# A change to a kernel

A Trainium2 kernel in raw Bass. Each change is traced through the code before it is run; then its result is given, and at the end why.

## The inputs

From the reference program:

~~~python
kernel_name = 'mk_conv_preact_d2_conv_nchw256_r2_dc9fe8'
~~~

The reference program's inputs, by name, type and shape:

~~~text
x: float32 [2, 128, 128, 128]
L0_conv_Wa: float32 [128, 128]
L0_conv_ba: float32 [128]
L0_conv_Wb: float32 [128, 128]
L0_conv_bb: float32 [128]
L0_conv_Wg: float32 [128, 128]
L0_conv_bg: float32 [128]
L0_conv_Wo: float32 [128, 128]
L0_conv_bo: float32 [128]
L1_conv_w_off: float32 [18, 128, 3, 3]
L1_conv_b_off: float32 [18]
L1_conv_w_def: float32 [128, 128, 3, 3]
~~~

## The kernel

This version passes the check below. Parts that the changes do not touch are left out, as marked.

~~~python
from contextlib import ExitStack
import concourse.bass as bass
from concourse import mybir
IMGS, CH, HH, WW = 2, 128, 128, 128
P = 128
GC = 4
GROUPS = IMGS * CH // GC
GPI = CH // GC
FG = GC * WW
TAPS, NOFF = 9, 18
REACH = 2
MARGIN = REACH + 1
BR, WC, UW = 8, 4, 64
HR = BR // 2
RPI, SIDES = HH // BR, WW // UW
BPI = RPI * SIDES
BANDS = IMGS * BPI
CENTERS = UW + 2
CW = CENTERS * HR
WINDOWS = -(-CENTERS // WC)
STEPS = WINDOWS - 1
WIN = WC * HR
SRC_R, SRC_C = BR + 2 * MARGIN, WC + 2 * REACH
NEAR_R = HR + 2 * REACH
COPIES = 2
WPIX = SRC_R * SRC_C
# ... lines 27 to 33 left out
BW = BR * UW
# ... lines 35 to 43 left out
F16 = mybir.dt.float16
# ... lines 45 to 49 left out
RAW_AT = 96
CONST_AT = RAW_AT + NOFF
BIAS_AT = CONST_AT + 2 + RAMPS
BIAS_PARTS = 3
SUM_ROWS = BIAS_AT + BIAS_PARTS
TROWS = 3
HALF = BW // 2
# ... lines 57 to 63 stand in the diff
W_STEPS = 16
FINAL_STEPS = 14
KROWS = CONE + CROWS
AXIS_ROWS = 32
OWN = 3 * TAPS
PIXEL_SCALE, WEIGHT_TOP = 128.0, 8192.0
DEF, OFF = 0, 1
def wait(eng, sem, n):
    if isinstance(n, int) and n <= 0:
        return
    eng.wait_ge(sem, n)
# ... lines 75 to 83 left out
def preact_conv_kernel(nc, x, Wa, ba, Wb, bb, Wg, bg, Wo, bo, w_off, b_off, w_def,
                       ident_d, group_mask_d, select_d, select_all_d, coords_d, out):
    with ExitStack() as ctx:
        def sb(name, shape, dt=F32):
            return ctx.enter_context(nc.sbuf_tensor(name, shape, dt))
        def sem(name):
            return ctx.enter_context(nc.semaphore(name))
# ... lines 91 to 95 left out
        pairs = [ctx.enter_context(nc.psum_tensor(f"pair{i}", [P, 2, 512], F32)) for i in range(2)]
        bank = [pairs[0][:, 0], pairs[0][:, 1], pairs[1][:, 0], pairs[1][:, 1]]
        bank += [ctx.enter_context(nc.psum_tensor(f"bank{i}", [P, 512], F32))[:]
                 for i in range(4, 8)]
        XR, BATCH = 8, 4
# ... lines 101 to 108 left out
        w_abg_hi, w_abg_lo = (abg_space[:, 3 * (i + 2) * P // 2:3 * (i + 3) * P // 2].bitcast(F16)
# ... lines 110 to 118 left out
        w_hi, w_lo = (sb(n, [P, TAPS, P], F16) for n in ("w_hi", "w_lo"))
        woff = sb("woff", [P, TAPS, 2 * 32], F16)
# ... lines 121 to 123 left out
        w_top_all, w_scale, unscale = (sb(n, [P, 2]) for n in ("w_top_all", "w_scale", "unscale"))
        select = sb("select", [SUM_ROWS, 2, P], F16)
        BR2 = XR // BATCH
        XA = 6
        weights = sb("weights", [P, 2, 2 * TAPS, CW])
        xg = (weights[:, 1].rearrange("p k c -> p (k c)")[:, 0:XR * FG]
# ... lines 130 to 137 left out
        ramps = z[:, 0].rearrange("p w r c -> p (w r c)")[:, 0:BW // 2].bitcast(BF16)
        samples_hi, samples_lo = (sb(n, [P, 2, 2 * TAPS, CW], F16)
# ... lines 140 to 152 left out
        s6 = sb("s6", [P, BATCH, 6])
# ... lines 154 to 163 left out
        norm_band = sb("norm_band", [P, 2, IMGS, BPI])
        raw = sb("raw", [P, RING * RB, PADC])
        far_raw = raw[:, 0:SRC_R, :].rearrange("p r w -> p (r w)")
# ... lines 167 to 175 stand in the diff
        zT_flat = zT[:, TAPS:].rearrange("p w c -> p (w c)")
        w_offs = zT_flat[:, 0:TAPS * NOFF].rearrange("p (k c) -> p k c", k=TAPS)
        select_all = (zT_flat[:, 2 * P:(2 + TAPS) * P].bitcast(BF16)
                      .rearrange("p (j c) -> p j c", j=NOFF))
        chosen = (zT_flat[:, (2 + TAPS) * P:(3 + TAPS) * P].bitcast(BF16)
                  .rearrange("p (h c) -> p h c", h=2))
        w_work = [weights[:, 0].rearrange("p k c -> p (k c)")[:, 0:TAPS * P],
                  weights[:, 0].rearrange("p k c -> p (k c)")[:, TAPS * P:TAPS * (P + NOFF)]]
# ... lines 184 to 187 left out
        w_his, w_los = ([both[0][:], both[1][:, :, 0:NOFF]]
# ... lines 189 to 192 left out
        bias_parts = (y[0:1, 1, :].bitcast(F16)[:, 0:BIAS_PARTS * 2 * P]
                      .rearrange("p (i c) -> p i c", i=BIAS_PARTS))
        far_band = sb("far_band", [BANDS, 1])
        far_any = sb("far_any", [1, 1])
        flags = sb("flags", [1, BANDS], I32)
# ... lines 198 to 201 left out
        middle = ramps[0:NOFF]
        parts = sb("parts", [P, BW], BF16)
        offs, rest = hy_far[0:NOFF, 0], hy_far[0:NOFF, 1]
        row_in, row_z, row_zT = (hy_far[:, 2, i * P:(i + 1) * P] for i in range(3))
        far_dist, far_hats = hx_far[:, 0:2], hx_far[:, 2:4]
        samples, far_weights = (weights[:, i].rearrange("p k c -> p (k c)")[:, 0:TAPS * BW]
# ... lines 208 to 218 left out
        select_set = sem("select_set")
# ... lines 220 to 255 left out
        final = sem("final")
        raw_in = [sem(f"raw_in{s}") for s in range(RING)]
        z_ready = sem("z_ready")
        z_near_ready = sem("z_near_ready")
# ... lines 260 to 265 stand in the diff
        dist_ready = sem("dist_ready")
        reached = sem("reached")
        hat_out = [sem(f"hat_out{s}") for s in range(AHEAD)]
        hat_in = [sem(f"hat_in{i}") for i in range(PIECES)]
# ... lines 270 to 275 stand in the diff
        sampled = sem("sampled")
        samples_ready = sem("samples_ready")
        lows_ready = sem("lows_ready")
        scaling = sem("scaling")
# ... lines 280 to 293 left out
        g_weights_ready, g_added, g_y_ready = (
            sem(f"g_{n}") for n in ("weights_ready", "added", "y_ready"))
# ... lines 296 to 327 left out
        B_T, B_A, B_B, B_G, B_AB, B_O, B_ST, B_W = range(8)
        B_OFF, B_CONV, B_ZT, B_S = 0, 2, 3, (4, 5, 6, 7)
# ... lines 330 to 336 left out
        def sampled_step(n, p):
            first, end = step_columns(p)
            return (bank[B_S[(STEPS * n + p) % len(B_S)]][:, 0:2 * TAPS * (end - first)]
                    .rearrange("p (k c) -> p k c", k=2 * TAPS))
# ... lines 341 to 347 stand in the diff
        def first_block(n):
            return n // BPI * BLOCKS + n % BPI // SIDES * (BR // RB)
        def last_unit(block):
            b = min(block % BLOCKS // (BR // RB), RPI - 1)
            return block // BLOCKS * BPI + b * SIDES + SIDES - 1
        def block_landed(block):
# ... lines 354 to 360 stand in the diff
                    if kind in stages and 0 <= m < BANDS:
                        stages[kind](m, m % 2, j)
        block = ctx.enter_context(nc.Block())
        @block.sync
        def _(sp):
# ... lines 366 to 384 left out
            sp.dma_start(bias_off[0:NOFF, :],
# ... lines 386 to 389 left out
            sp.wait_ge(select_set, 2)
            sp.dma_start(ramps[CONST_AT:CONST_AT + 1, :], coords_d[0:1]).then_inc(in_select, 16)
            def load_ramp(row, of, columns, source):
                for h in range(2):
                    sp.dma_start(
                        ramps[row:row + 1, :].rearrange("p (w h r) -> p h w r", h=2, r=HR)
                        [:, h, columns],
                        coords_d[of:of + 1, :].rearrange("p (w h r) -> p w h r", h=2, r=HR)
                        [:, source, h],
                        allow_slow_non_contiguous=True).then_inc(in_select, 16)
            for i in range(BIAS_PARTS):
                sp.dma_start(ramps[BIAS_AT + i:BIAS_AT + i + 1, :],
                             coords_d[0:1]).then_inc(in_select, 16)
            load_ramp(CONST_AT + 1, 1, slice(0, UW), slice(0, UW))
            load_ramp(CONST_AT + 2, 2, slice(0, UW), slice(0, UW))
            for kx in range(1, RAMPS):
                load_ramp(CONST_AT + 2 + kx, 2, slice(0, UW - kx), slice(kx, UW))
                load_ramp(CONST_AT + 2 + kx, 2, slice(UW - kx, UW), slice(UW % WC, UW % WC + kx))
            own = (select_d.rearrange("p (g k) (c r) -> p g c r k", g=TROWS, r=SRC_R))
            sp.dma_start(chosen[CONST_AT + 1:CONST_AT + 2, 0, 0:SRC_R * TAPS],
                         coords_d[0:1, 0:SRC_R * TAPS]).then_inc(in_select, 16)
            for g in range(TROWS):
                at = g * TROWS * SRC_R
                sp.dma_start(
                    chosen[CONST_AT:CONST_AT + 1, 0, at:at + TROWS * SRC_R]
# ... lines 415 to 418 left out
            for kx in range(TROWS):
                row = CONST_AT + 2 + kx
                sp.dma_start(across[row:row + 1, :, kx:kx + 1],
                             coords_d[0:1, 0:SRC_C * TROWS].rearrange("p (c k) -> p c k", k=1),
                             allow_slow_non_contiguous=True).then_inc(in_select, 16)
            for k in range(TAPS):
                sp.dma_start(
                    chosen[CONST_AT:CONST_AT + 1, 1, 0:SRC_C * TAPS]
# ... lines 427 to 430 left out
            sp.dma_start(bias_row[:, P + RAW_AT:P + CONST_AT],
# ... lines 432 to 439 left out
            def store_x1(g, s):
                wait(sp, x1_ready, g + 1)
                sp.dma_start(x1_groups[bass.ds(g, 1), MARGIN:MARGIN + HH]
                             .rearrange("g r f w -> (g r) f w"),
# ... lines 444 to 450 stand in the diff
                    sp.wait_ge(bias_set, BIAS_STEPS)
                    for i in range(BIAS_PARTS):
                        sp.dma_start(select[BIAS_AT + i:BIAS_AT + i + 1],
# ... lines 454 to 478 left out
            def spread_hats(n):
                sp.wait_ge(*hats_landed(n))
                for i in range(PIECES):
                    h, g = divmod(i, TROWS)
                    wait(sp, weights_ready, PIECES * (n - 1) + i + 1)
                    top = g + h * HR
# ... lines 485 to 496 left out
            def store_hats(n):
                sp.wait_ge(hats_ready, n + 1)
# ... lines 499 to 516 left out
            for n in range(BANDS + 2):
# ... lines 518 to 522 left out
                if n + 2 < BANDS:
                    spread_hats(n + 2)
                if n + AHEAD < BANDS:
                    store_hats(n + AHEAD)
            for s in range(2):
                sp.wait_ge(y_out[s], 16 * BANDS // SIDES // 2)
# ... lines 529 to 532 left out
            def far_band_io(img, b, side, n):
# ... lines 534 to 545 left out
                sp.dma_start(out[bass.ds(img, 1), :, bass.ds(b * BR, BR), side * UW:(side + 1) * UW]
                             .rearrange("b c r w -> (b c) r w"),
                             y[:, 0, 0:BW].rearrange("p (r w) -> p r w", r=BR)).then_inc(g_y_out, 16)
# ... lines 549 to 553 left out
        def _(pe):
# ... lines 555 to 570 left out
            def turn(g, s):
# ... lines 572 to 576 left out
                for f in range(GC):
                    mm = nc.tensor.transpose(bank[B_T][:, f * P:(f + 1) * P],
                                             xg[:, s, f * WW:(f + 1) * WW], ident[:])
                mm.then_inc(x_turned, 1)
            def gate(g):
                wait(pe, gated_ready, g + 1)
                wait(pe, x1_ready, g)
                for f in range(GC):
                    mm = nc.tensor.matmul(bank[B_O][:, f * P:(f + 1) * P],
                                          gated[:, f * P:(f + 1) * P], w_o[:],
                                          start=True, stop=True)
                mm.then_inc(o_done, 1)
# ... lines 589 to 592 left out
            for j in range(3):
                mm = nc.tensor.transpose(bank[B_W][0:1, j * P:(j + 1) * P], abg_most[:, j:j + 1],
                                         ident[:])
            mm.then_inc(abg, 1)
# ... lines 597 to 601 left out
            def group(g, s):
# ... lines 603 to 617 left out
                for f in range(GC):
                    columns = slice(f * P, (f + 1) * P)
                    for i, (part, w) in enumerate(((xT_hi, w_abg_hi), (xT_hi, w_abg_lo),
                                                   (xT_lo, w_abg_hi))):
                        mm = nc.tensor.matmul(bank[B_B][:, columns], part[:, columns], w[:, 1],
                                              start=(i == 0), stop=(i == 2))
                mm.then_inc(b_done, 1)
# ... lines 625 to 636 left out
                for f in range(GC):
                    mm = nc.tensor.matmul(bank[B_AB][:, f * P:(f + 1) * P],
                                          bm[:, f * P:(f + 1) * P], aT[:, f * P:(f + 1) * P],
                                          start=True, stop=True)
                mm.then_inc(ab_done, 1)
                if known and g == 4:
                    pe.wait_ge(scaling, 4)
                    for j in (DEF, OFF):
                        mm = nc.tensor.transpose(bank[B_W][0:1, j * P:(j + 1) * P],
                                                 w_most[:, j:j + 1], ident[:])
                    mm.then_inc(scaling, 1)
                elif known and g == 6:
# ... lines 649 to 660 left out
            def conv(n, u, k):
# ... lines 662 to 664 left out
                for w_part, part in ((w_hi, samples_hi), (w_lo, samples_hi), (w_hi, samples_lo)):
                    mm = nc.tensor.matmul(bank[B_CONV].rearrange("p (h c) -> p h c", h=2),
                                          w_part[:, k, :],
                                          part[:, u, k::TAPS, k % 3 * HR:k % 3 * HR + HALF],
                                          start=(k == 0 and (w_part, part) == (w_hi, samples_hi)),
                                          stop=(k == TAPS - 1 and part is samples_lo))
                if k == TAPS - 1:
                    mm.then_inc(conv_done, 1)
            def locate(n, u, _):
                pe.wait_ge(off_split, n + 1)
                wait(pe, dist_ready, n)
# ... lines 676 to 687 stand in the diff
                    wait(pe, weights_ready, PIECES * (n + 1))
                if p % 4 == 0:
                    a, v = zT_copied(n, p // 4)
# ... lines 691 to 695 left out
                for w in range(p, -(-end // WIN)):
                    c0, c1 = w * WIN, min((w + 1) * WIN, CW)
                    mm = nc.tensor.matmul(
                        sampled_step(n, p)[:, :, c0 - first:c1 - first],
                        zT[0:WPIX, u * WINDOWS + w, :],
                        weights[0:WPIX, u, :, c0:c1],
                        start=True, stop=True)
                mm.then_inc(sampled, 1)
            def turn_windows(n, u, g):
# ... lines 705 to 711 left out
                for w in ws:
                    mm = nc.tensor.transpose(
                        bank[B_ZT][0:WPIX, (w % 4) * P:(w % 4 + 1) * P],
                        z[:, u, w].rearrange("p r c -> p (r c)"),
                        ident[:])
                mm.then_inc(z_turned, 1)
            def convolve_offsets(left):
                q = 4
                for k in range(TAPS):
                    ky, kx = k // 3, k % 3
                    at = 32 * (k % q)
                    mm = nc.tensor.matmul(
                        bank[B_OFF][at:at + NOFF, :].rearrange("p (w r) -> p w r", r=BR),
                        w_offs[:, k, :],
                        raw[:, MARGIN - 1 + ky:MARGIN - 1 + ky + BR,
                            left + MARGIN - 1 + kx:left + MARGIN - 1 + kx + UW]
                        .rearrange("p r w -> p w r"),
                        start=(k < q), stop=(k + q >= TAPS), tile_position=(0, at))
                return mm
            def convolve_offset_parts(n):
                products = [(z_hi, k, 2 * 32, k % 2 * 64) for k in range(TAPS)]
                products += [(z_lo, k, 32, (64, 0, 96, 32)[k % 4]) for k in range(TAPS)]
                for i, (pixels, k, width, at) in enumerate(products):
                    if i == TAPS:
                        pe.wait_ge(z_lo_ready, n + 1)
                    ky, kx = k // 3, k % 3
                    mm = nc.tensor.matmul(
                        bank[B_OFF][at:at + width, :].rearrange("p (w r) -> p w r", r=BR),
                        woff[:, k, 0:width], pixels[:, kx:kx + UW, ky:ky + BR],
                        start=(i < 2), stop=(i + 4 >= len(products)), tile_position=(0, at))
                return mm
            def offsets(n, u, _):
# ... lines 744 to 746 left out
            pe.wait_ge(select_set, SELECT_STEPS)
            pe.wait_ge(bias_placed, 16 * BIAS_PARTS)
            pe.wait_ge(scaling, W_STEPS)
            bands(pe, {"c": conv, "Q": locate, "s": sample, "T": turn_windows, "O": offsets})
            pe.wait_ge(far_step, 1)
            nc.tensor.transpose(bank[B_OFF][0:BANDS, 0:P], farthest[:],
                                ident[:]).then_inc(far_step, 1)
            pe.wait_ge(far_step, 3)
            nc.tensor.transpose(bank[B_OFF][0:1, 0:BANDS], far_band[:],
                                ident[0:BANDS, 0:BANDS]).then_inc(far_step, 1)
            def far_band_products(img, b, side, n):
# ... lines 758 to 762 left out
                with pe.Fori(0, HH) as h:
# ... lines 764 to 767 left out
                    for k in range(TAPS):
                        for d in range(2):
                            mm = nc.tensor.matmul(pairs[0][:, d, :],
                                                  select_all[0:KROWS, 2 * k + d, :],
                                                  parts[0:KROWS, :], start=True, stop=True)
                        mm.then_inc(g_coord_done, 1)
# ... lines 774 to 779 left out
                for k in range(TAPS):
                    mm = nc.tensor.matmul(bank[B_CONV], w_defs[:, k, :], samples[:, k, :],
                                          start=(k == 0), stop=(k == TAPS - 1))
                mm.then_inc(g_conv_done, 1)
# ... lines 784 to 789 left out
        def _(act):
# ... lines 791 to 793 left out
            def norm_x(g, s):
# ... lines 795 to 800 left out
                nc.scalar.activation(xT[:], bank[B_T], ACT.Identity,
                                     bias=nbias[:, s // BATCH, s % BATCH:s % BATCH + 1],
                                     scale=rstd[:, s // BATCH, s % BATCH:s % BATCH + 1]
# ... lines 804 to 810 left out
            def group(g, s):
# ... lines 812 to 816 left out
                nc.scalar.activation(aT[:], bank[B_A], ACT.Identity, bias=bias_a[:],
                                     scale=abg_unscale[:, 0:1]).then_inc(aT_ready, 1)
# ... lines 819 to 822 left out
                nc.scalar.activation(gT[:], bank[B_G], ACT.Sigmoid, bias=bias_g[:],
                                     scale=abg_unscale[:, 2:3]).then_inc(gT_ready, 1)
            over(act, XR, XR, GROUPS, XR, group)
            def make_z(n, u, half):
# ... lines 827 to 840 left out
                done = nc.scalar.activation(
                    z[:, u, :, rows, :], patches, ACT.Relu,
                    bias=norm_band[:, 1].rearrange("p b n -> p (b n)")[:, n:n + 1],
                    scale=norm_band[:, 0].rearrange("p b n -> p (b n)")[:, n:n + 1])
                if rows.stop == SRC_R:
                    done.then_inc(z_ready, 1)
            def cast_z(n, u, half):
                if half == 1:
                    act.wait_ge(z_near_ready, n + 1)
                    wait(act, off_done, n)
                    nc.scalar.activation(z_hi[:], z_near[:], ACT.Copy).then_inc(z_hi_ready, 1)
# ... lines 852 to 859 left out
                for r0, r1, src in ((0, whole, at), (whole, BR + 2, 0)):
                    if r0 == r1:
                        continue
                    done = nc.scalar.activation(
                        z_near[:, :, r0:r1],
                        raw[:, src:src + r1 - r0, left:left + UW + 2].rearrange("p r w -> p w r"),
                        ACT.Relu,
                        bias=norm_band[:, 1].rearrange("p b n -> p (b n)")[:, n:n + 1],
                        scale=norm_band[:, 0].rearrange("p b n -> p (b n)")[:, n:n + 1])
# ... lines 869 to 879 stand in the diff
                wait(act, reached, n)
                nc.scalar.activation(dist[:], pairs[0][:], ACT.Abs).then_inc(dist_ready, 1)
            def copy_samples(n, u, p):
                wait(act, sampled, STEPS * n + p + 1)
                if p == 0:
                    wait(act, conv_done, n - 1)
                c0, c1 = step_columns(p)
                nc.scalar.activation(samples_hi[:, u, :, c0:c1], sampled_step(n, p),
                                     ACT.Copy).then_inc(samples_ready, 1)
            def copy_windows(n, u, g):
# ... lines 890 to 894 left out
                c, at = min(4, WINDOWS - 4 * g), u * WINDOWS + 4 * g
                nc.scalar.copy(zT[0:WPIX, at:at + c, :].rearrange("p w c -> p (w c)"),
                               bank[B_ZT][0:WPIX, 0:c * P]).then_inc(zT_a, 1)
            act.wait_ge(select_set, SELECT_STEPS)
# ... lines 899 to 905 stand in the diff
            nc.vector.memset(ones_row[:], 1.0).then_inc(const_set, 1)
            nc.vector.memset(minus_half[:], -0.5).then_inc(const_set, 1)
            def row_stats(g, s):
# ... lines 909 to 915 left out
            def deviations(c, s):
# ... lines 917 to 920 left out
                nc.vector.tensor_tensor(dev[:, s], mv[:, s, :, 0], mg[:, s, :, 0],
                                        ALU.subtract).then_inc(dev_ready, 1)
                dve.wait_ge(dev_ready, c + 1)
                nc.vector.tensor_tensor(dev2[:, s], dev[:, s], dev[:, s],
                                        ALU.mult).then_inc(dev2_ready, 1)
            def variance(c, s):
                dve.wait_ge(var_summed, c + 1)
                nc.vector.scalar_tensor_tensor(
                    out=spread[:, s], in0=bank[B_ST][:, 2 * BATCH:3 * BATCH], scalar=EPS,
                    in1=mg[:, s, :, 1], op0=ALU.add, op1=ALU.add).then_inc(spread_ready, 1)
                dve.wait_ge(spread_ready, c + 1)
                nc.vector.tensor_scalar(vare[:, s], spread[:, s], PIXEL_SCALE ** -2, None,
                                        ALU.mult).then_inc(vare_ready, 1)
            def norm_bias(c, s):
                dve.wait_ge(rstd_ready, c + 1)
                nc.vector.scalar_tensor_tensor(
                    out=nbias[:, s], in0=mg[:, s, :, 0], scalar=-1.0,
                    in1=rstd[:, s], op0=ALU.mult, op1=ALU.mult).then_inc(nb_ready, 1)
            def add_x(g, s):
# ... lines 940 to 947 left out
                nc.vector.tensor_tensor(
                    h, bank[B_O].rearrange("p (f w) -> p f w", f=GC),
                    x_bo[:, s % 2, :].rearrange("p (f w) -> p f w", f=GC),
                    ALU.add).then_inc(x1_ready, 1)
                dve.wait_ge(x1_ready, g + 1)
                nc.vector.bn_stats(s6[:, r, :], h).then_inc(bn2_done, 1)
            def x1_means(g, s):
                nc.vector.bn_aggr(mv1[:, s // BATCH, s % BATCH, :],
                                  s6[:, s % BATCH, :]).then_inc(mv1_ready, 1)
# ... lines 957 to 961 left out
            def largest_abg():
                dve.wait_ge(in_f32, 160)
                nc.vector.scalar_tensor_tensor(out=w_abg_work[:], in0=w_abg[:], scalar=-1.0,
                                               in1=w_abg[:], op0=ALU.mult,
# ... lines 966 to 969 left out
            def scale_abg():
# ... lines 971 to 978 left out
                nc.vector.tensor_scalar(abg_unscale[:], abg_top_all[:],
                                        1 / (PIXEL_SCALE * WEIGHT_TOP), None, ALU.mult)
                for j in range(3):
                    ins = nc.vector.tensor_scalar(w_abg_work[:, j], w_abg[:, j],
                                                  abg_scale[:, j:j + 1], WEIGHT_TOP, ALU.mult,
                                                  ALU.mult)
# ... lines 985 to 988 left out
                nc.vector.tensor_tensor(w_abg_lo[:], w_abg_work[:], w_abg_hi[:],
                                        ALU.subtract).then_inc(abg, 1)
            def scale_weights(g):
                if g == 2:
                    dve.wait_ge(in_def, 32)
                    dve.wait_ge(in_off, IN_OFF)
                    for j in (DEF, OFF):
                        nc.vector.scalar_tensor_tensor(
                            out=w_work[j], in0=w_flat[j], scalar=-1.0, in1=w_flat[j],
                            op0=ALU.mult, op1=ALU.max).then_inc(scaling, 1)
                elif g == 3:
                    dve.wait_ge(scaling, 2)
                    for j in (DEF, OFF):
                        nc.vector.tensor_reduce(w_most[:, j:j + 1], w_work[j], AX.X,
                                                ALU.max).then_inc(scaling, 1)
                elif g == 4:
                    dve.wait_ge(select_set, 2)
                    for t in range(TROWS):
                        at = t * TROWS * SRC_R
                        nc.vector.tensor_copy(
                            chosen[0:RAW_AT, 0, at:at + TROWS * SRC_R]
                            .rearrange("p (o k) -> p o k", k=TROWS),
                            select_all[0:RAW_AT, :, 0:SRC_R]
                            .rearrange("p (g k d) o -> p g d o k", g=TROWS, d=2)[:, t, 0])
                    nc.vector.tensor_copy(
                        chosen[0:RAW_AT, 1, 0:SRC_C * TAPS].rearrange("p (o k) -> p o k", k=TAPS),
                        select_all[0:RAW_AT, :, 0:SRC_C]
                        .rearrange("p (k d) o -> p d o k", d=2)[:, 1]).then_inc(select_set, 2)
                    for q in range(0, RAW_AT, 32):
                        nc.vector.tensor_copy(chosen[q:q + 32, 1, RAW_AT:RAW_AT + NOFF],
                                              ident[q:q + 32, q:q + NOFF]).then_inc(select_set, 1)
                elif g == 5:
                    dve.wait_ge(scaling, 5)
                    nc.vector.tensor_reduce(
                        w_top[:], bank[B_W][0:1, 0:2 * P].rearrange("p (j c) -> p j c", j=2),
                        AX.X, ALU.max).then_inc(scaling, 1)
# ... lines 1025 to 1033 stand in the diff
            for g in range(XA):
                row_stats(g, g)
                dve.wait_ge(bn_done, g + 1)
                row_means(g, g)
# ... lines 1038 to 1049 left out
            def group(g, s):
# ... lines 1051 to 1059 left out
                nc.vector.scalar_tensor_tensor(
# ... lines 1061 to 1064 left out
                    op0=ALU.mult, op1=ALU.add).then_inc(bm_ready, 1)
# ... lines 1066 to 1084 left out
                nc.vector.tensor_tensor(gated[:], bank[B_AB], gT[:],
                                        ALU.mult).then_inc(gated_ready, 1)
# ... lines 1087 to 1102 left out
            nc.vector.tensor_tensor(devs[:], mv2[:, :, 0], mg2[:, :, 0],
                                    ALU.subtract).then_inc(final, 1)
            dve.wait_ge(final, 3)
            nc.vector.tensor_tensor(devs2[:], devs[:], devs[:], ALU.mult).then_inc(final, 1)
            dve.wait_ge(final, 5)
            nc.vector.scalar_tensor_tensor(
                out=vare2[:], in0=bank[B_ST][:, 2 * GROUPS:3 * GROUPS], scalar=EPS,
                in1=mg2[:, :, 1], op0=ALU.add, op1=ALU.add).then_inc(final, 1)
            dve.wait_ge(final, 6)
            for j, per_group in enumerate((vare2[:], mg2[:, :, 0])):
                nc.vector.tensor_tensor(
                    picked[:, j], per_group.rearrange("p (b g) -> p b g", b=IMGS),
                    group_mask[:].rearrange("p (b g) -> p b g", b=1)
                    .broadcast_to([P, IMGS, GPI]), ALU.mult).then_inc(final, 1)
            dve.wait_ge(final, 8)
            for j in range(2):
                nc.vector.tensor_reduce(stats_c[:, j, :], picked[:, j], AX.X,
                                        ALU.add).then_inc(final, 1)
            dve.wait_ge(final, 11)
            nc.vector.scalar_tensor_tensor(
                out=norm_c[:, 1, :], in0=stats_c[:, 1, :], scalar=-1.0, in1=norm_c[:, 0, :],
                op0=ALU.mult, op1=ALU.mult).then_inc(final, 1)
            dve.wait_ge(final, 12)
            for j in range(2):
                nc.vector.tensor_scalar(
                    norm_band[:, j],
                    norm_c[:, j, :].rearrange("p (b n) -> p b n", n=1)
                    .broadcast_to([P, IMGS, BPI]), PIXEL_SCALE, None, ALU.mult).then_inc(final, 1)
            dve.wait_ge(pad_out, 16 * 3 * IMGS)
            nc.vector.memset(hx_flat, 0.0).then_inc(hats_cleared, 1)
            for r in range(BATCH):
# ... lines 1134 to 1147 stand in the diff
                    dve.wait_ge(*hats_landed(n - 1))
                nc.vector.tensor_scalar(hats[:], dist[:], -1.0, 0.0, ALU.add,
                                        ALU.min).then_inc(hats_ready, 1)
            def reach_of(n, u, _):
                dve.wait_ge(dist_ready, n + 1)
                nc.vector.tensor_reduce(farthest[RAW_AT:CONST_AT, bass.ds(n, 1)],
                                        dist[RAW_AT:CONST_AT, 1, :], AX.X,
                                        ALU.max).then_inc(reached, 1)
            def copy_samples_lo(n, u, p):
# ... lines 1157 to 1159 left out
                c0, c1 = step_columns(p)
                nc.vector.scalar_tensor_tensor(
                    out=samples_lo[:, u, :, c0:c1], in0=sampled_step(n, p),
                    scalar=1.0, in1=samples_hi[:, u, :, c0:c1],
                    op0=ALU.mult, op1=ALU.subtract).then_inc(lows_ready, 1)
            def split_z(n, u, half):
# ... lines 1166 to 1168 left out
                nc.vector.tensor_tensor(z_lo[:], z_near[:], z_hi[:],
                                        ALU.subtract).then_inc(z_lo_ready, 1)
            def copy_windows(n, u, g):
# ... lines 1172 to 1177 left out
                nc.vector.tensor_copy(zT[0:WPIX, at:at + c, :].rearrange("p w c -> p (w c)"),
                                      bank[B_ZT][0:WPIX, 0:c * P]).then_inc(zT_v, 1)
            def add_x1(n, u, k):
# ... lines 1181 to 1187 left out
                to = y[:, b % 2, :].rearrange("p (r w) -> p r w", r=BR)
                of = bank[B_CONV].rearrange("p (h w r) -> p h r w", h=2, r=HR)
                for h in range(2):
                    cut = min(max(whole - h * HR, 0), HR)
                    for r0, r1 in ((0, cut), (cut, HR)):
                        if r0 == r1:
                            continue
                        src = (at + h * HR + r0) % (RING * RB)
                        added = nc.vector.scalar_tensor_tensor(
                            out=to[:, h * HR + r0:h * HR + r1, left:left + UW],
                            in0=of[:, h, r0:r1], scalar=unscale[:, DEF:DEF + 1],
                            in1=raw[:, src:src + r1 - r0, MARGIN + left:MARGIN + left + UW],
                            op0=ALU.mult, op1=ALU.add)
                added.then_inc(y_ready, 1)
            dve.wait_ge(scaling, W_STEPS)
            bands(dve, {"c": add_x1, "P": split_offsets, "G": make_hats, "R": reach_of,
                        "s": copy_samples_lo, "T": copy_windows, "h": split_z})
            dve.wait_ge(reached, BANDS)
# ... lines 1206 to 1208 left out
            nc.vector.tensor_reduce(far_band[:], bank[B_OFF][0:BANDS, 0:P], AX.X,
                                    ALU.max).then_inc(far_step, 1)
            dve.wait_ge(far_step, 4)
            nc.vector.tensor_reduce(far_any[:], bank[B_OFF][0:1, 0:BANDS], AX.X,
                                    ALU.max).then_inc(far_step, 1)
            nc.vector.tensor_scalar(flags[:], bank[B_OFF][0:1, 0:BANDS], float(REACH),
# ... lines 1215 to 1222 left out
            def next_row(img, b):
                dve.wait_ge(band_row_set, img + b + 1)
                nc.vector.tensor_scalar(band_row[:], band_row[:], float(BR), None,
                                        ALU.add).then_inc(band_row_set, 1)
                dve.wait_ge(band_row_set, img + b + 2)
                after_wait(dve)
            def far_band_weights(img, b, side, n):
# ... lines 1230 to 1234 left out
                step(nc.vector.tensor_scalar(
                    norm_now[:], norm_band[:].rearrange("p j b n -> p j (b n)")
                    [:, :, bass.ds(n, 1)].rearrange("p j n -> p (j n)"), 1 / PIXEL_SCALE, None,
                    ALU.mult), 1)
                step(nc.vector.tensor_scalar(far_raw, far_raw, norm_now[:, 0:1],
                                             norm_now[:, 1:2], ALU.mult, ALU.add), 2)
# ... lines 1241 to 1243 left out
                step(nc.vector.tensor_scalar(offs, bank[B_OFF][0:NOFF, :], bias_off[0:NOFF, :], None,
                                             ALU.add), 3)
                for j in (1, 2, 3):
                    step(nc.vector.tensor_tensor(
                        offs, bank[B_OFF][32 * j:32 * j + NOFF, :], offs, ALU.add), 3 + j)
                step(nc.vector.tensor_copy(parts[PART0:PART0 + NOFF, :], offs), 7)
                step(nc.vector.tensor_tensor(rest, offs, parts[PART0:PART0 + NOFF, :],
                                             ALU.subtract), 8)
                step(nc.vector.tensor_copy(middle, rest), 9)
                step(nc.vector.tensor_tensor(parts[PART2:PART2 + NOFF, :], rest, middle,
                                             ALU.subtract), 10)
# ... lines 1255 to 1259 left out
                with dve.Fori(0, HH) as h:
# ... lines 1261 to 1269 left out
                    for k in range(TAPS):
# ... lines 1271 to 1282 left out
                        nc.vector.tensor_tensor(far_weights, far_hats[:, 0, :],
                                                far_hats[:, 1, :],
                                                ALU.mult).then_inc(g_weights_ready, 1)
                        dve.wait_ge(g_sampled, row * TAPS + k + 1)
                        nc.vector.tensor_tensor(samples[:, k, :], bank[B_S[0]],
                                                samples[:, k, :], ALU.add).then_inc(g_added, 1)
                    step(nc.vector.tensor_scalar(row_shift[:], row_shift[:], -1.0, None,
                                                 ALU.add), ROW_STEPS, at)
                dve.wait_ge(g_conv_done, n + 1)
                dve.wait_ge(g_res_in, 16 * n + 16)
                nc.vector.tensor_tensor(
                    y[:, 0, 0:BW].rearrange("p (r w) -> p r w", r=BR),
                    res[:, 0, :].rearrange("p (r w) -> p r w", r=BR),
                    bank[B_CONV].rearrange("p (w r) -> p r w", r=BR),
                    ALU.add).then_inc(g_y_ready, 1)
# ... lines 1298 to 1305 left out
        def _(pool):
# ... lines 1307 to 1309 left out
            nc.gpsimd.memset(chosen, 0.0).then_inc(select_set, 1)
            nc.gpsimd.memset(ramps[:], 0.0).then_inc(select_set, 1)
# ... lines 1312 to 1326 left out
            def low_x(g):
                wait(pool, xT_hi_ready, g + 1)
                nc.gpsimd.tensor_tensor(xT_lo[:], xT[:], xT_hi[:],
                                        ALU.subtract).then_inc(xT_lo_ready, 1)
            low_x(0)
            def split_bias(step):
                if step == 0:
                    pool.wait_ge(in_bias, 16)
                    of = bias_row[:, P + RAW_AT:P + CONST_AT]
# ... lines 1336 to 1347 left out
                else:
                    nc.gpsimd.tensor_tensor(bias_rest, left, bias_parts[:, step // 2],
                                            ALU.subtract).then_inc(bias_set, 1)
            def group(g, s):
# ... lines 1352 to 1358 left out
                nc.gpsimd.tensor_tensor(
# ... lines 1360 to 1362 left out
                    ALU.add).then_inc(xbo_ready, 1)
# ... lines 1364 to 1372 left out
                elif step == 1:
                    pool.wait_ge(scaling, 9)
                    for j in (DEF, OFF):
                        nc.gpsimd.tensor_scalar(
                            w_work[j], w_flat[j], w_scale[:, j:j + 1], WEIGHT_TOP,
                            ALU.mult, ALU.mult).then_inc(scaling, 1)
                elif step == 2:
                    pool.wait_ge(scaling, 11)
                    for j in (DEF, OFF):
                        nc.gpsimd.tensor_copy(w_his[j], w_split[j]).then_inc(scaling, 1)
                elif step == 3:
                    pool.wait_ge(scaling, 13)
                    for j in (DEF, OFF):
                        nc.gpsimd.tensor_tensor(w_los[j], w_split[j], w_his[j],
                                                ALU.subtract).then_inc(scaling, 1)
                    nc.gpsimd.tensor_scalar(
                        unscale[:], w_top_all[:], 1 / (PIXEL_SCALE * WEIGHT_TOP), None,
                        ALU.mult).then_inc(scaling, 1)
            over(pool, XR, XR, GROUPS, XR, group)
            pool.wait_ge(final, 10)
            nc.gpsimd.tensor_tensor(norm_c[:, 0, :], stats_c[:, 0, :], minus_half[:, 0:IMGS],
                                    ALU.pow).then_inc(final, 1)
# ... lines 1395 to 1412 stand in the diff
    import numpy as np
    import concourse.bacc as bacc
    from concourse.bass_utils import run_bass_kernel_spmd
    chan = np.arange(CH)
    group_mask = (chan[:, None] // GC == np.arange(GPI)[None]).astype(np.float32)
    select = np.zeros((2 * AXIS_ROWS, TAPS, WPIX), np.float32)
    select_all = np.zeros((P, NOFF, P), np.float32)
    q = np.arange(WPIX)
    for k in range(TAPS):
        for d in range(2):
            j = 2 * k + d
            for p, part in enumerate((PART0, PART1, PART2)):
                select[d * AXIS_ROWS + p * TAPS + k, k] = 1
# ... lines 1426 to 1428 left out
            select[d * AXIS_ROWS + OWN, k] = REACH + shift - own
            select[d * AXIS_ROWS + OWN + 1, k] = 1
            select_all[CONE, j] = (0, -1)[d] + shift - (0, 1)[d] * np.arange(P)
            select_all[CONE + (1, 3)[d], j] = 1
    w, r = np.divmod(np.arange(BW), BR)
    coords = np.stack([np.ones(BW), r, w % WC, w]).astype(ml_dtypes.bfloat16)
    arrays = {
        "x": x, "Wa": L0_conv_Wa, "ba": L0_conv_ba, "Wb": L0_conv_Wb, "bb": L0_conv_bb,
        "Wg": L0_conv_Wg, "bg": L0_conv_bg, "Wo": L0_conv_Wo, "bo": L0_conv_bo,
        "w_off": np.asarray(L1_conv_w_off).reshape(NOFF, CH, TAPS).transpose(1, 2, 0),
# ... lines 1439 to 1441 left out
        "select": select.astype(ml_dtypes.bfloat16),
# ... lines 1443 to 1451 left out
~~~

## The check

Each version is built for the chip and then run in the instruction-level simulator with its race detector on. The run must end, and the outputs must be finite and agree with the reference within bounds. A version can fail by a data race, a semaphore race, a deadlock, NaN or inf, wrong values, a read of memory that it has not written, or a refusal by the build. The simulator fills memory that was never written with NaN and refuses most reads of bytes that still belong to an earlier tile.

## Change 1, to the kernel above

~~~diff
--- before.py
+++ after.py
@@ -57,7 +57,9 @@
 CHUNK = TROWS * HALF
 PIECES = 2 * TAPS // TROWS
 IN_OFF = 16 * 3
-IN_SELECT, SELECT_STEPS = 16 * (29 + BIAS_PARTS), 8
+SUMS = 32 + NOFF
+PIECES_BEFORE_LOW, EDGES = 2, 4
+IN_SELECT, SELECT_STEPS = 16 * (29 + BIAS_PARTS), 9
 BIAS_STEPS = 8
 BAND_STEPS, ROW_STEPS = 12, 2 + 4 * TAPS
 ABG_STEPS = 11
@@ -167,9 +169,10 @@
         z_near = (abg_space[:, 0:(UW + 2) * (BR + 2)]
                   .rearrange("p (w r) -> p w r", w=UW + 2))
         z_hi, z_lo = (sb(n, [P, UW + 2, BR + 2], F16) for n in ("z_hi", "z_lo"))
-        offs_hi, offs_lo = (sb(n, [SUM_ROWS, BW], F16) for n in ("offs_hi", "offs_lo"))
+        offs_parts = sb("offs_parts", [SUM_ROWS, BW], F16)
         farthest = sb("farthest", [P, BANDS])
         dist = sb("dist", [P, 2, BW])
+        offs_far, offs_sum = (dist[0:64, i] for i in range(2))
         hats = sb("hats", [P, 2, BW])
         zT = sb("zT", [P, 2 * WINDOWS, P])
         w_defs = zT[:, 0:TAPS, :]
@@ -260,6 +263,8 @@
         z_hi_ready = sem("z_hi_ready")
         z_lo_ready = sem("z_lo_ready")
         off_done = sem("off_done")
+        off_far = sem("off_far")
+        off_summed = sem("off_summed")
         off_high = sem("off_high")
         off_split = sem("off_split")
         located = sem("located")
@@ -270,6 +275,7 @@
         hats_ready = sem("hats_ready")
         hats_cleared = sem("hats_cleared")
         weights_ready = sem("weights_ready")
+        edges_set = sem("edges_set")
         z_turned = sem("z_turned")
         zT_a = sem("zT_a")
         zT_v = sem("zT_v")
@@ -341,7 +347,7 @@
         def by_column_tap(tile):
             return tile.rearrange("p u (a b) c -> p u a b c", b=3)
         ORDER = [(step[0], int(step[1:])) for step in (
-            "h0 s0 s1 s2 k0 h1 c0 c1 s3 s4 T0 k1 z0 z1 O0 s5 s6 P0 k2 c2 c3 s7 s8 T1 c4 k3 c5 s9 s10 "
+            "h0 s0 s1 s2 k0 h1 c0 c1 s3 s4 T0 k1 z0 z1 O0 s5 P0 s6 p0 k2 c2 c3 s7 s8 T1 c4 k3 c5 s9 s10 "
             "Q0 k4 c6 G0 T2 s11 s12 c7 k5 T3 s13 s14 c8 T4 s15 R0").split()]
         def hats_landed(n):
             return hat_out[n % AHEAD], 16 * 2 * (COPIES + 1) * (n // AHEAD + 1)
@@ -354,7 +360,7 @@
             return raw_in[block % RING], 16 * (block // RING + 1)
         def bands(eng, stages):
             ahead = {"c": -1, "s": 0, "k": 1, "T": 1, "z": 2, "h": 3, "O": 3, "P": 3, "Q": 3,
-                     "G": 3, "R": 3}
+                     "G": 3, "R": 3, "p": 3}
             for n in range(-AHEAD, BANDS + 1):
                 for kind, j in ORDER:
                     m = n + ahead[kind]
@@ -444,7 +450,7 @@
                              x1g[:, s % BATCH]).then_inc(x1_out[s % BATCH], 16)
             def group(g, s):
                 if isinstance(g, int) and g == 5:
-                    sp.wait_ge(select_set, SELECT_STEPS - 1)
+                    sp.wait_ge(select_set, SELECT_STEPS - 2)
                     sp.dma_start(chosen[RAW_AT:RAW_AT + NOFF], chosen[0:NOFF]
                                  ).then_inc(in_select, 16)
                 if isinstance(g, int) and g == 7:
@@ -676,12 +682,9 @@
                 by_half = "p (w h r) -> p h w r"
                 for axis in range(2):
                     to = pairs[0][:, axis, :].rearrange("p (h w r) -> p h w r", h=2, r=HR)
-                    nc.tensor.matmul(to, select[:, axis, :],
-                                     offs_hi[:].rearrange(by_half, h=2, r=HR),
-                                     start=True, stop=False)
-                    mm = nc.tensor.matmul(to, select[0:CONST_AT, axis, :],
-                                          offs_lo[0:CONST_AT, :].rearrange(by_half, h=2, r=HR),
-                                          start=False, stop=True)
+                    mm = nc.tensor.matmul(to, select[:, axis, :],
+                                          offs_parts[:].rearrange(by_half, h=2, r=HR),
+                                          start=True, stop=True)
                 mm.then_inc(located, 1)
             def sample(n, u, p):
                 if p == 0:
@@ -869,11 +872,16 @@
                 done.then_inc(z_near_ready, 1)
             def evict_offsets(n, u, _):
                 act.wait_ge(off_done, n + 1)
+                wait(act, hats_ready, n)
+                wait(act, reached, n)
+                nc.scalar.activation(
+                    offs_far[0:SUMS, :], bank[B_OFF][64:64 + SUMS, :], ACT.Copy,
+                    scale=unscale[64:64 + SUMS, OFF:OFF + 1]).then_inc(off_far, 1)
+            def round_offsets(n, u, _):
+                act.wait_ge(off_summed, n + 1)
                 wait(act, located, n)
-                nc.scalar.activation(
-                    offs_hi[0:CONST_AT, :],
-                    bank[B_OFF][0:CONST_AT, :], ACT.Copy,
-                    scale=unscale[0:CONST_AT, OFF:OFF + 1]).then_inc(off_high, 1)
+                nc.scalar.activation(offs_parts[0:SUMS, :], offs_sum[0:SUMS, :],
+                                     ACT.Copy).then_inc(off_high, 1)
             def distances(n, u, _):
                 act.wait_ge(located, n + 1)
                 wait(act, hats_ready, n)
@@ -899,7 +907,7 @@
             act.wait_ge(scaling, W_STEPS)
             act.wait_ge(final, FINAL_STEPS)
             bands(act, {"Q": distances, "s": copy_samples, "T": copy_windows,
-                        "z": make_z, "h": cast_z, "O": evict_offsets})
+                        "z": make_z, "h": cast_z, "O": evict_offsets, "p": round_offsets})
         @block.vector
         def _(dve):
             nc.vector.memset(average[:], 1.0 / P).then_inc(const_set, 1)
@@ -1025,9 +1033,11 @@
                 elif g == 6:
                     dve.wait_ge(in_select, IN_SELECT + 16)
                     nc.vector.tensor_copy(select[0:BIAS_AT], chosen[0:BIAS_AT])
-                    nc.vector.tensor_copy(offs_hi[RAW_AT:SUM_ROWS, :],
+                    nc.vector.memset(offs_parts[:], 0.0).then_inc(select_set, 1)
+                elif g == 7:
+                    dve.wait_ge(select_set, SELECT_STEPS - 1)
+                    nc.vector.tensor_copy(offs_parts[RAW_AT:SUM_ROWS, :],
                                           ramps[RAW_AT:SUM_ROWS, :]).then_inc(select_set, 1)
-                elif g == 7:
                     dve.wait_ge(scaling, 7)
                     nc.vector.tensor_scalar(w_top_all[:], bank[B_W][:, 0:2], TINY, None,
                                             ALU.max).then_inc(scaling, 1)
@@ -1134,14 +1144,12 @@
                 dve.wait_ge(x1_out[r], 16 * GROUPS // BATCH)
             nc.vector.memset(hy_flat, 0.0).then_inc(hats_cleared, 1)
             def split_offsets(n, u, _):
-                dve.wait_ge(off_high, n + 1)
-                wait(dve, located, n)
+                dve.wait_ge(off_far, n + 1)
+                wait(dve, off_split, n)
                 nc.vector.scalar_tensor_tensor(
-                    out=offs_lo[0:CONST_AT, :],
-                    in0=bank[B_OFF][0:CONST_AT, :],
-                    scalar=unscale[0:CONST_AT, OFF:OFF + 1],
-                    in1=offs_hi[0:CONST_AT, :],
-                    op0=ALU.mult, op1=ALU.subtract).then_inc(off_split, 1)
+                    out=offs_sum[0:SUMS, :], in0=bank[B_OFF][0:SUMS, :],
+                    scalar=unscale[0:SUMS, OFF:OFF + 1], in1=offs_far[0:SUMS, :],
+                    op0=ALU.mult, op1=ALU.add).then_inc(off_summed, 1)
             def make_hats(n, u, _):
                 dve.wait_ge(dist_ready, n + 1)
                 if n > 0:
@@ -1395,18 +1403,32 @@
             for kx in range(3):
                 for c0, c1 in ((0, kx * HR), (kx * HR + HALF, CW)):
                     if c0 < c1:
-                        nc.gpsimd.memset(by_column_tap(weights)[0:WPIX, :, :, kx, c0:c1], 0.0)
+                        nc.gpsimd.memset(by_column_tap(weights)[0:WPIX, :, :, kx, c0:c1],
+                                         0.0).then_inc(edges_set, 1)
             def weigh(n, u, i):
                 pool.wait_ge(hat_in[i], 32 * n + 32)
                 if i == 0:
                     wait(pool, sampled, STEPS * (n - 1))
+                if i == 0 and n == 0:
+                    pool.wait_ge(off_split, 2)
+                if i == PIECES_BEFORE_LOW and n + 2 < BANDS:
+                    pool.wait_ge(off_split, n + 3)
                 first = weights[0:WPIX, u, i * TROWS, :]
                 to = bass.AP(tensor=first.tensor, offset=first.offset,
                              ap=[first.ap[0], [CW + HR, TROWS], [1, HALF]])
                 nc.gpsimd.tensor_tensor(to, hy_all[0:WPIX, i * TROWS:(i + 1) * TROWS, :],
                                         hx_all[0:WPIX, i * TROWS:(i + 1) * TROWS, :],
                                         ALU.mult).then_inc(weights_ready, 1)
-            bands(pool, {"k": weigh})
+            def low_offsets(n, u, _):
+                pool.wait_ge(off_high, n + 1)
+                wait(pool, located, n)
+                if n >= 2:
+                    pool.wait_ge(weights_ready, PIECES * (n - 2) + PIECES_BEFORE_LOW)
+                else:
+                    pool.wait_ge(edges_set, EDGES)
+                nc.gpsimd.tensor_tensor(offs_parts[64:64 + SUMS, :], offs_sum[0:SUMS, :],
+                                        offs_parts[0:SUMS, :], ALU.subtract).then_inc(off_split, 1)
+            bands(pool, {"k": weigh, "p": low_offsets})
 def kernel(x, L0_conv_Wa, L0_conv_ba, L0_conv_Wb, L0_conv_bb, L0_conv_Wg, L0_conv_bg, L0_conv_Wo,
            L0_conv_bo, L1_conv_w_off, L1_conv_b_off, L1_conv_w_def):
     import ml_dtypes
~~~

### Trace

1. The hunks in order.
- Constants: `SUMS = 32 + NOFF` = 50, `PIECES_BEFORE_LOW` = 2, `EDGES` = 4, `SELECT_STEPS` 8 to 9.
- `offs_hi`, `offs_lo` become one F16 tile `offs_parts`; `offs_far`, `offs_sum` alias `dist[0:64, 0]`, `dist[0:64, 1]`.
- New semaphores `off_far`, `off_summed`, `edges_set`.
- `ORDER`: "O0 s5 P0 s6 p0 k2"; `ahead["p"] = 3`.
- SP: wait on `select_set` at `SELECT_STEPS - 2`.
- PE `locate`: one matmul per axis on `offs_parts`.
- ACT: `evict_offsets` copies `bank[B_OFF][64:114]` to `offs_far[0:50]`; `round_offsets` writes `offs_parts[0:50]`.
- DVE: memset of `offs_parts` at g == 6, ramp copy at g == 7; `split_offsets` writes `offs_sum`.
- Pool: memsets increment `edges_set`; `weigh` waits on `off_split`; `low_offsets` writes `offs_parts[64:114]`.

2. `select_set` counts. Pool gives 2; DVE at g == 4 gives 2 + 3; total 7. SP waited 8 - 1 = 7 and now waits 9 - 2 = 7. The memset makes 8, the g == 7 wait is 8, the copy makes 9. PE and ACT wait 9. The `select` copy carries no increment and precedes an incrementing DVE instruction on a queue that the Trainium skill, "PSUM — Partial Sum Buffer", calls strict FIFO. Memset and ramp copy are separated by the wait for 8. `edges_set`: kx = 0 gives one range, kx = 1 two, kx = 2 two candidates, (0, 8) and (264, 264), the last empty. 1 + 2 + 1 = 4 = `EDGES`.

3. Which rows of `offs_parts` hold what? `RAW_AT` = 96, `CONST_AT` = 114. `load_ramp` runs `kx in range(1, RAMPS)` and `across` uses rows `CONST_AT + 2 + kx` for three kx, which points to `RAMPS` = 3; the defining line is left out. Constants sit from row 114 up. `low_offsets` writes rows 64 to 113, one short of the constants. Rows 50 to 63 keep the memset zero, so the matmul reads nothing unwritten.

4. Do the values survive? `woff` holds hi at columns 0:18 and lo at 32:50. The hi products land at PSUM partitions 0 and 64 with width 64; the lo products at 64, 0, 96, 32. The offset is the sum of four blocks at 0, 32, 64, 96. Now `offs_sum[0:18]` = block 0 + block 64, `offs_sum[32:50]` = block 32 + block 96. Hi halves land at rows 0 and 32, lo halves at 64 and 96. `chosen` rows 0:96 repeat the selector per 32-row part, and rows 96:114 are copied from `chosen[0:NOFF]`, so the matmul still sums all four blocks. Rows 18:32 come from `woff` columns 18:32, already read by the old `0:CONST_AT` copy. The constants entered once before (`offs_hi` only) and enter once now. The arithmetic agrees.

5. The alias on `dist`, band n = 5. `evict_offsets(5)` writes `dist[0:50, 0]` after `hats_ready >= 5` and `reached >= 5`, the two readers of `dist(4)`, both later than `dist_ready >= 5`. `split_offsets(5)` writes `dist[0:50, 1]` after `off_far >= 6`, which carries those waits, and after `off_split >= 5`, Pool's read for band 4; that itself followed `off_high >= 5`, ACT's read. `distances(5)` overwrites `dist` after `located >= 6`, which follows `off_split >= 6`, `off_high >= 6`, `off_summed >= 6`. Every reader of the aliases lies on that chain. For n = 0 the `wait` helper skips the zero counts; band 63 behaves as band 5.

6. `offs_parts` reuse. `round_offsets(n)` and `low_offsets(n)` both wait `located >= n` before overwriting. `locate(n)` waits `off_split >= n + 1`. Ordered both ways.

7. PSUM. `bank[B_OFF]` is `pairs[0][:, 0]`. ACT reads partitions 64:114, then DVE reads 0:50 after `off_far`; `locate(n)` writes the bank only after `off_split >= n + 1`, downstream of both. The next `offsets` matmuls come after `locate` on PE; their waits (lines 744 to 746) are left out.

8. A cycle through the new waits? In trip t each engine runs O0(t+3), P0(t+3), p0(t+3), k2(t+1), Q0(t+3).
- Pool `low_offsets(m)` waits `weights_ready >= 6(m-2) + 2`: k0, k1 of band m - 2 = t + 1, issued earlier in the same trip. For m = 3, t = 0: 8 = six of band 0 plus two of band 1.
- `weigh(n, 2)` waits `off_split >= n + 3`, the count after `low_offsets(n + 2)`, placed just before. n = 61 waits 64, reached; n = 62 skips.
- `weigh(0, 0)` at t = -1 waits 2: bands 0 and 1 ran at t = -3, -2, provided `AHEAD` (left out) is at least 3, as stages with ahead 3 require.
- ACT `round_offsets` sits after s6 and waits DVE P0, which sits after DVE s5; DVE s5 needs ACT s5, earlier. PE s6 needs a bank freed by s2. No loop.
- `evict_offsets(n)` waits G0 and R0 of the previous trip; DVE R0(n-1) precedes in that trip and needs only ACT Q0(n-1).
No wait points forward on its own queue.

9. Operand legality.
- ACT copy from PSUM start 64 to SBUF start 0, scale at 64, 50 partitions: quadrant starts, a single tensor input. The Trainium skill does not say that ScalarE refuses such a shift.
- DVE `scalar_tensor_tensor`: one PSUM input; `in1` and the pointer scalar both start at partition 0, so the NCC_IBIR297 comparison in the Trainium skill, "VectorE: DVE Perf Modes", is met.
- Pool `tensor_tensor`: both inputs in SBUF at partition 0, output at partition 64, fp32 and F16 mixed as in `low_x`. The Trainium skill, "GPSIMD Engine Reference", gives core k partitions 16k to 16k+15 for ordinary compute and warns that consecutive Pool instructions are no barrier across cores. An output 64 partitions from its inputs is the one doubtful operand. The code brackets it: the wait on `weights_ready` or `edges_set` completes every earlier Pool instruction, and the wait on `off_split` in `weigh` holds the next. For bands 0 and 1 the neighbours are the memsets, the other `low_offsets` (ordered through `located`), and `weigh(0, 0)`. No printed line refuses it.

10. Semaphores. `off_far`, `off_summed`, `off_high`, `off_split` each have one incrementing engine, one step per band, and each wait names a reachable count. Space shrinks by one tile.

11. Weighing. Counts match, the alias chain is closed, the sums agree and no cycle appears. The riskiest new memory access is the write of `offs_far` into `dist`, closed by `wait(act, hats_ready, n)` and `wait(act, reached, n)`. The remaining risks are a refusal of the partition-shifted Pool output, then a report on the `select` copy that lacks its own increment. The version is expected to pass.

Verdict before the run: it passes the check (chance of passing: 70 in 100).

### Result

The version passed the check. It also gave the right result on a Trainium2 chip.

## Why change 1 passed

A near version failed with a data race:

~~~text
RaceCondition: Serialization hazard (Pool instruction with Q7 core 0 writing SBUF partitions 64-79 then Pool instruction with Q7 core 4 writing SBUF partitions 64-79): the earlier instruction is Pool instruction #183 and engine Pool is only synchronized with Pool instructions through #182 when the current instruction issues; two Q7 cores both reading, or both writing, the same 16 SBUF partitions at the same time can corrupt data and hang the Pool engine (seen on trn2 hardware). Make the Pool engine wait for the earlier instruction's completion before it issues the current one.
Earlier instruction:
[cut]
~~~

From that version to this one:

~~~diff
--- before.py
+++ after.py
@@ -1410,4 +1410,6 @@
                 if i == 0:
                     wait(pool, sampled, STEPS * (n - 1))
+                if i == 0 and n == 0:
+                    pool.wait_ge(off_split, 2)
                 if i == PIECES_BEFORE_LOW and n + 2 < BANDS:
                     pool.wait_ge(off_split, n + 3)
~~~

The riskiest new access is `low_offsets`, whose inputs start at partition 0 and whose output is `offs_parts[64:64 + SUMS, :]`. The near version's message shows such an instruction as Q7 core 0 writing partitions 64-79. A later Pool instruction then writes those 16 partitions from core 4. On trn2 this has been seen to corrupt data and hang the engine, as the message says; the near version was not run on a chip.

The deciding rule comes from the message: two Q7 cores must not both read, or both write, the same 16 partitions at once, whatever the bytes, so Pool must wait for the earlier completion. The Trainium skill, "GPSIMD Engine Reference", is narrower: consecutive Pool instructions are no barrier between cores, and its warning concerns stale reads.

The pair is cut from the message. It is likely `low_offsets(1)`, then `weigh(0, 0)`, which writes `weights[0:WPIX]`; `WPIX` = 14 × 8 = 112 includes 64-79. Bands 0 and 1 have no `k2` behind them, since that would be band n - 2 < 0, so the first `off_split >= n + 3` wait, in `weigh(0, 2)`, comes only after `weigh(0, 0)` has issued, too late for them. `if i == 0 and n == 0: pool.wait_ge(off_split, 2)` holds `weigh(0, 0)` until both have completed. From band 2 on, `weights_ready` before and `off_split, n + 3` after do the same work.

The trace in hindsight. The forecast was right. Step 9 decided it: it named the output 64 partitions from its inputs as the doubtful operand, listed the bracketing waits and `weigh(0, 0)` as a neighbour; step 8 counted that wait of 2. Step 9's fixed map of core k to partitions 16k to 16k+15 is false for an output starting at 64: the cores are counted from the operand's start partition, so core 0 handles 64 to 79 there. Step 11 ranked the `dist` alias first and feared a refusal of the shifted output; the near version shows the danger there was the clash between cores. Steps 3, 4, 7 and 8 rested on left-out lines (`RAMPS`, the layout of `woff`, the waits of `offsets`, `AHEAD`). The check and the chip run settle the shifted ScalarE and Pool operands and the `select` copy without an increment for this version.

To carry over. When a change adds a Pool instruction whose output starts on other partitions than its inputs, check that the Pool instructions before and after it on those partitions are separated from it by completion waits. Run the pipeline's first trips by hand, where the steady-state neighbour carrying the wait is skipped.
